# A change to a kernel

A Trainium2 kernel in Tile. Each change is traced through the code before it is run; then its result is given, and at the end why.

## The inputs

From the reference program:

~~~python
kernel_name = 'mk_gnn_preln_d1_gnn_r32_7f1e64'
_drawn_inputs = setup_inputs
def setup_inputs(seed: int=0):
    np.random.seed(seed)
    _w = jnp.asarray
    def _rec_inputs():
        import jax
        import jax.numpy as jnp
        _gk = jax.random.key(seed)
        x = -0.0003929 + 0.9999 * jax.random.normal(jax.random.fold_in(_gk, 1), (512, 1024), jnp.float32)
        _s = jax.random.randint(jax.random.fold_in(_gk, 2), (4096,), 0, 512, jnp.int32)
        _d = jax.random.randint(jax.random.fold_in(_gk, 3), (4096,), 0, 512, jnp.int32)
        _loop = jnp.arange(512, dtype=jnp.int32)
        src = jnp.concatenate([_s, _d, _loop])
        dst = jnp.concatenate([_d, _s, _loop])
        _o = jnp.argsort(dst, stable=True)
        src = src[_o]
        dst = dst[_o]
        return (x, src, dst)
    x, src, dst = _rec_inputs()
    def _L0_gnn_setup():
        import jax, jax.numpy as jnp
        import numpy as np
        NH, NO = (128, 384)
        N = NH + NO
        E_HH, E_OO, E_HO = (256, 1280, 512)
        E = E_HH + E_OO + E_HO
        D = 1024
        key = jax.random.key(seed)
        ks = jax.random.split(key, 12)
        w = lambda k, s: jax.random.normal(k, s, jnp.float32) * 0.02
        return {'n_f': jax.random.normal(ks[0], (N, D), jnp.float32), 'W_hh': w(ks[1], (2 * D, D)), 'b_hh': jnp.zeros((D,), jnp.float32), 'W_oo': w(ks[2], (2 * D, D)), 'b_oo': jnp.zeros((D,), jnp.float32), 'W_ho': w(ks[3], (2 * D, D)), 'b_ho': jnp.zeros((D,), jnp.float32), 'W_a': w(ks[4], (D, 1)), 'b_a': jnp.zeros((1,), jnp.float32), 'W_hn': w(ks[5], (2 * D, D)), 'b_hn': jnp.zeros((D,), jnp.float32), 'W_on': w(ks[6], (2 * D, D)), 'b_on': jnp.zeros((D,), jnp.float32), 'edge_src': jax.random.randint(ks[7], (E,), 0, N, jnp.int32), 'edge_dst': jax.random.randint(ks[8], (E,), 0, N, jnp.int32)}
    _L0_gnn_all = _L0_gnn_setup()
    _L0_gnn_in = {k: v for k, v in _L0_gnn_all.items() if k in ('W_hh', 'b_hh', 'W_oo', 'b_oo', 'W_ho', 'b_ho', 'W_a', 'b_a', 'W_hn', 'b_hn', 'W_on', 'b_on')}
    del _L0_gnn_all
    return {'x': x, 'src': src, 'dst': dst, 'L0_gnn_W_hh': _L0_gnn_in['W_hh'], 'L0_gnn_b_hh': _L0_gnn_in['b_hh'], 'L0_gnn_W_oo': _L0_gnn_in['W_oo'], 'L0_gnn_b_oo': _L0_gnn_in['b_oo'], 'L0_gnn_W_ho': _L0_gnn_in['W_ho'], 'L0_gnn_b_ho': _L0_gnn_in['b_ho'], 'L0_gnn_W_a': _L0_gnn_in['W_a'], 'L0_gnn_b_a': _L0_gnn_in['b_a'], 'L0_gnn_W_hn': _L0_gnn_in['W_hn'], 'L0_gnn_b_hn': _L0_gnn_in['b_hn'], 'L0_gnn_W_on': _L0_gnn_in['W_on'], 'L0_gnn_b_on': _L0_gnn_in['b_on']}
def setup_inputs(seed=0):
    import zlib
    import numpy as np
    out = dict(_drawn_inputs(seed))
    spreads = {'L0_gnn_b_hh': (0.0, 2.0),
     'L0_gnn_b_oo': (0.0, 2.0),
     'L0_gnn_b_ho': (0.0, 0.8),
     'L0_gnn_b_hn': (0.0, 0.1),
     'L0_gnn_b_on': (0.0, 0.1)}
    factors = {'L0_gnn_W_hh': 8.0, 'L0_gnn_W_oo': 8.0, 'L0_gnn_W_ho': 6.667, 'L0_gnn_W_a': 6.285}
    for name, (base, spread) in spreads.items():
        noise = np.random.default_rng([zlib.crc32(name.encode()), seed]).standard_normal(out[name].shape)
        drawn = base * np.exp(spread * noise) if base else spread * noise
        out[name] = jnp.asarray(drawn.astype(out[name].dtype))
    for name, factor in factors.items():
        out[name] = (out[name] * factor).astype(out[name].dtype)
    return out
~~~

## The kernel

This version passes the check below. Parts that the changes do not touch are left out, as marked.

~~~python
from collections import deque
from contextlib import ExitStack
import concourse.bass as bass
import concourse.tile as tile
from concourse import bass_isa, mybir
from concourse._compat import with_exitstack
from concourse.masks import make_identity
F32 = mybir.dt.float32
F32R = mybir.dt.float32r
BF16 = mybir.dt.bfloat16
F16 = mybir.dt.float16
I32 = mybir.dt.int32
AF = mybir.ActivationFunctionType
ALU = mybir.AluOpType
AX = mybir.AxisListType
PSUM = bass.MemoryType.PSUM
# ... lines 17 to 27 stand in the diff
    for c in range(2):
        nc.vector.bn_stats(out=st[:, c], in_=xt[:, c * (D // 2):(c + 1) * (D // 2)])
    mv = pool.tile([P, 2], F32, name=f"{tag}_mv")
    nc.vector.bn_aggr(out=mv, in_=st)
    v = pool.tile([P, 4], F32, name=f"{tag}_rs")
    nc.vector.tensor_scalar(v[:, 0:1], mv[:, 1:2], EPS, None, op0=ALU.add)
    nc.scalar.activation(v[:, 3:4], v[:, 0:1], AF.Sqrt)
    nc.vector.reciprocal(v[:, 1:2], v[:, 3:4])
    nc.vector.tensor_tensor(v[:, 2:3], v[:, 1:2], v[:, 1:2], ALU.mult)
    nc.vector.tensor_scalar(v[:, 2:3], v[:, 2:3], v[:, 0:1], -0.5, op0=ALU.mult, op1=ALU.mult)
    nc.vector.tensor_scalar(v[:, 2:3], v[:, 2:3], 1.5, v[:, 1:2], op0=ALU.add, op1=ALU.mult)
    nc.vector.tensor_scalar(v[:, 3:4], mv[:, 0:1], v[:, 2:3], -1.0, op0=ALU.mult, op1=ALU.mult)
    nc.scalar.activation(out, xt, AF.Relu, bias=v[:, 3:4], scale=v[:, 2:3])
def general_path(tc, x, src, dst, W, b, w_a, b_a, out):
    nc = tc.nc
    N, D = x.shape
    P = 128
    KD = D // P
    MT = N // P
    NT = src.shape[0] // P
    H = 512
    NH = D // H
    types = [("hh", 0, 2), ("oo", 2, 12), ("ho", 12, NT)]
    kinds = {}
    for t, lo, hi in types:
        for j in range(lo, hi):
            kinds[j] = t
    with ExitStack() as ctx:
        cp = ctx.enter_context(tc.tile_pool(name="ge_c", bufs=1))
        wp = ctx.enter_context(tc.tile_pool(name="ge_w", bufs=1))
        wk = ctx.enter_context(tc.tile_pool(name="ge_k", bufs=2))
        ps = ctx.enter_context(tc.tile_pool(name="ge_p", bufs=2, space=PSUM))
        pa = ctx.enter_context(tc.tile_pool(name="ge_a", bufs=1, space=PSUM))
        ident = cp.tile([P, P], F32, name="ge_ident")
        make_identity(nc, ident)
# ... lines 63 to 69 left out
        wab = cp.tile([P, D], F32, name="ge_wa")
        nc.sync.dma_start(out=wab, in_=w_a.rearrange("d o -> o d").to_broadcast([P, D]))
# ... lines 72 to 74 left out
        for name, ap in (("s", src), ("d", dst)):
# ... lines 76 to 80 left out
            nc.tensor.transpose(pt[:, :NT], row, ident[:NT, :NT])
# ... lines 82 to 86 left out
        src_f, src_i = idx["s"]
        dst_f, dst_i = idx["d"]
        h = cp.tile([P, MT, D], F32, name="ge_h")
        hT = cp.tile([P, KD, N], F32, name="ge_hT")
        for m in range(MT):
            xt = wk.tile([P, D], F32, name="ge_x")
            nc.sync.dma_start(out=xt, in_=x[m * P:(m + 1) * P])
            layernorm_relu(nc, wk, xt, h[:, m], "ge")
            for k in range(KD):
                pt = ps.tile([P, H], F32, name="ge_mm")
                nc.tensor.transpose(pt[:, :P], h[:, m, k * P:(k + 1) * P], ident)
                nc.scalar.copy(hT[:, k, m * P:(m + 1) * P], pt[:, :P])
        def half_product(lhsT, w_top, bias, put, ms):
            for n in range(NH):
                wt = wp.tile([P, KD, H], F32, name="ge_wt")
# ... lines 102 to 106 left out
                for m in ms:
                    pt = ps.tile([P, H], F32, name="ge_mm")
                    for k in range(KD):
                        nc.tensor.matmul(pt, lhsT[:, k, m * P:(m + 1) * P], wt[:, k], start=(k == 0),
                                         stop=(k == KD - 1 and bias is None))
# ... lines 112 to 115 left out
        for t, _, _ in types:
            for part in range(2):
                tab = tc.dram_tile([N, D], F32, name=f"ge_t_{t}{part}")
                tabs[t, part] = tab
                def put(m, n, pt, tab=tab):
                    o = wk.tile([P, H], F32, name="ge_o")
                    nc.scalar.copy(o, pt)
                    nc.scalar.dma_start(out=tab[m * P:(m + 1) * P, n * H:(n + 1) * H], in_=o)
                half_product(hT, W[t][part * D:(part + 1) * D], b[t] if part else None, put, range(MT))
# ... lines 125 to 127 left out
        for j in range(NT):
            a = wk.tile([P, D], F32, name="ge_ga")
            nc.gpsimd.indirect_dma_start(out=a, out_offset=None, in_=tabs[kinds[j], 0],
                                         in_offset=bass.IndirectOffsetOnAxis(ap=src_i[:, j:j + 1], axis=0))
            c = wk.tile([P, D], F32, name="ge_gb")
            nc.gpsimd.indirect_dma_start(out=c, out_offset=None, in_=tabs[kinds[j], 1],
                                         in_offset=bass.IndirectOffsetOnAxis(ap=dst_i[:, j:j + 1], axis=0))
# ... lines 135 to 141 left out
        M = cp.tile([P, N], F32, name="ge_M")
        nc.gpsimd.partition_all_reduce(M, R, P, bass_isa.ReduceOp.max)
        nc.vector.tensor_scalar(M, M, LOW / 2, None, op0=ALU.max)
        mat_ps = pa.tile([P, MT, N], F32, name="ge_mat")
        for j in range(NT):
            pen = wk.tile([P, N], F32, name="ge_pen")
            nc.vector.tensor_scalar(pen, iota, dst_f[:, j:j + 1], LOW, op0=ALU.not_equal, op1=ALU.mult)
            nc.vector.scalar_tensor_tensor(pen, pen, L[:, j:j + 1], M, op0=ALU.add, op1=ALU.subtract)
            ex = wk.tile([P, N], F32, name="ge_ex")
            nc.scalar.activation(ex, pen, AF.Exp)
            oh = wk.tile([P, N], F32, name="ge_oh")
            nc.vector.tensor_scalar(oh, iota, src_f[:, j:j + 1], None, op0=ALU.is_equal)
            for s in range(MT):
                nc.tensor.matmul(mat_ps[:, s], oh[:, s * P:(s + 1) * P], ex, start=(j == 0), stop=(j == NT - 1))
        mat = cp.tile([P, MT, N], F32, name="ge_mats")
        for s in range(MT):
            nc.vector.tensor_copy(mat[:, s], mat_ps[:, s])
        rden = cp.tile([P, MT], F32, name="ge_rden")
        for m in range(MT):
            pt = ps.tile([P, H], F32, name="ge_mm")
            for s in range(MT):
                nc.tensor.matmul(pt[:, :1], mat[:, s, m * P:(m + 1) * P], onec, start=(s == 0), stop=(s == MT - 1))
            nc.vector.tensor_scalar(rden[:, m:m + 1], pt[:, :1], 0.5, None, op0=ALU.max)
        nc.vector.reciprocal(rden, rden)
        zT = cp.tile([P, KD, N], F32, name="ge_zT")
        for k in range(KD):
            pt = ps.tile([P, H], F32, name="ge_mm")
            for s in range(MT):
                nc.tensor.matmul(pt, h[:, s, k * P:(k + 1) * P], mat[:, s], start=(s == 0), stop=(s == MT - 1))
            nc.vector.tensor_copy(zT[:, k], pt)
        top = cp.tile([P, MT, D], F32, name="ge_top")
        for t, ms in (("hn", range(0, 1)), ("on", range(1, MT))):
            def put_top(m, n, pt):
                nc.scalar.copy(top[:, m, n * H:(n + 1) * H], pt)
            half_product(hT, W[t][:D], b[t], put_top, ms)
            def put_out(m, n, pt):
# ... lines 178 to 181 left out
                xt = wk.tile([P, H], F32, name="ge_xo")
                nc.sync.dma_start(out=xt, in_=x[m * P:(m + 1) * P, cols])
                nc.vector.scalar_tensor_tensor(o, o, 0.0, xt, op0=ALU.max, op1=ALU.add)
                nc.scalar.dma_start(out=out[m * P:(m + 1) * P, cols], in_=o)
            half_product(zT, W[t][D:], None, put_out, ms)
def fast_path(tc, x, src, dst, W, b, w_a, b_a, out):
    nc = tc.nc
    N, D = x.shape
    P = 128
    KD = D // P
    MT = N // P
    NT = src.shape[0] // P
    H = 512
    NH = D // H
    WD = 64
    groups = [("hh", 0, 2)] + [("oo", 2 + 5 * i, 7 + 5 * i) for i in range(2)] + \
             [("ho", 12 + 7 * i, 19 + 7 * i) for i in range(8)]
    NG = len(groups)
    GM = 7
    first = {"hh": 0, "oo": 1, "ho": 3}
    BI = {t: i for i, t in enumerate(b)}
    ctx = ExitStack()
    with ctx:
        pool = lambda name, bufs, **k: ctx.enter_context(tc.tile_pool(name=name, bufs=bufs, **k))
        cp = pool("c", 1)
        wp = pool("w", NPIECE)
# ... lines 208 to 215 stand in the diff
        a_tab = {("ho", n): tc.dram_tile([N, H], F32, name=f"a_ho{n}") for n in range(NH)}
# ... lines 217 to 238 stand in the diff
                s = start and k == 0
# ... lines 240 to 245 stand in the diff
            nc.sync.dma_start(out=xts[m], in_=x[m * P:(m + 1) * P])
        rows = {}
        for name, ap in (("d", dst), ("s", src)):
            r = cp.tile([NT, P], I32, name=f"{name}_ri")
            nc.scalar.dma_start(out=r, in_=ap.rearrange("(j p) -> j p", p=P))
            rows[name] = r
        ident = cp.tile([P, P], F32, name="ident")
# ... lines 253 to 262 stand in the diff
                    nc.tensor.transpose(pt[:, i], h[:, (4 * c + i) * P:(4 * c + i + 1) * P], ident)
# ... lines 264 to 274 stand in the diff
            nc.vector.tensor_copy(f, rows[name])
            rf[name] = f
        d16 = cp.tile([NT, P], F16, name="d16")
        nc.vector.tensor_copy(d16, rows["d"])
        nc.scalar.dma_start(out=dst_row, in_=d16)
        mnx = cp.tile([NT, 2], F32, name="mnx")
        nc.vector.tensor_reduce(mnx[:, 0:1], rf["d"], axis=AX.X, op=ALU.min)
        nc.vector.tensor_reduce(mnx[:, 1:2], rf["d"], axis=AX.X, op=ALU.max)
        pt = pd.tile([P, 4, P], F32, name="pd")
        nc.tensor.transpose(pt[:, 0, :NT], rf["d"], ident[:NT, :NT])
        nc.tensor.transpose(pt[:, 1, :NT], rf["s"], ident[:NT, :NT])
        for i in range(2):
            nc.tensor.matmul(pt[:, 2 + i, :NT], mnx[:, i:i + 1].to_broadcast([NT, P]), ident[:NT, :NT],
                             start=True, stop=True)
# ... lines 289 to 292 left out
        src_i = cp.tile([P, NT], I32, name="src_i")
        nc.vector.tensor_copy(src_i, src_f)
# ... lines 295 to 298 left out
        for t, g0, ng, j0, nt in (("hh", 0, 1, 0, 2), ("oo", 1, 2, 2, 5), ("ho", 3, 8, 12, 7)):
            v = mm[:, :, j0:j0 + ng * nt].rearrange("p a (g t) -> p a g t", t=nt)
            nc.vector.tensor_reduce(base[:, g0:g0 + ng], v[:, 0], axis=AX.X, op=ALU.min)
            nc.vector.tensor_reduce(last[:, g0:g0 + ng], v[:, 1], axis=AX.X, op=ALU.max)
        nc.vector.tensor_scalar(base, base, float(N - WD), None, op0=ALU.min)
        nc.vector.tensor_tensor(last, last, base, ALU.subtract)
        flag = cp.tile([P, 1], F32, name="flag")
        nc.vector.tensor_reduce(flag, last, axis=AX.X, op=ALU.max)
        nc.vector.tensor_scalar(flag, flag, float(WD), None, op0=ALU.is_ge)
# ... lines 308 to 312 left out
        regs = [nc.values_load(ints[0:1, g:g + 1], engines=[mybir.EngineType.DVE, mybir.EngineType.Activation],
                               min_val=0, max_val=N - WD,
                               skip_runtime_bounds_check_because="the value is clamped to its range on chip")
                for g in range(NG)]
        rel = cp.tile([P, NT], F32, name="rel")
        for g, (t, j0, j1) in enumerate(groups):
            nc.vector.tensor_scalar(rel[:, j0:j1], dst_f[:, j0:j1], base[:, g:g + 1], None, op0=ALU.subtract)
        iota = cp.tile([P, WD], F32, name="iota")
        nc.gpsimd.iota(iota, pattern=[[1, WD]], base=0, channel_multiplier=0, allow_small_or_imprecise_dtypes=True)
        iota_n = cp.tile([P, N], F16, name="iota_n")
        nc.gpsimd.iota(iota_n, pattern=[[1, N]], base=0, channel_multiplier=0, allow_small_or_imprecise_dtypes=True)
        pmod = cp.tile([P, 1], F32, name="pmod")
        nc.gpsimd.iota(pmod, pattern=[[0, 1]], base=0, channel_multiplier=1, allow_small_or_imprecise_dtypes=True)
        over = cp.tile([P, 1], F32, name="over")
        nc.vector.tensor_scalar(over, pmod, float(WD), -float(WD), op0=ALU.is_ge, op1=ALU.mult)
        nc.vector.tensor_tensor(pmod, pmod, over, ALU.add)
        npwin = cp.tile([P, NG], F32, name="npwin")
        nc.vector.tensor_scalar(npwin, base, pmod, -1.0, op0=ALU.add, op1=ALU.mult)
        wab = cp.tile([P, D], F32, name="wab")
# ... lines 332 to 337 stand in the diff
            nc.scalar.dma_start(out=braw[i:i + 1], in_=b[t][None, :])
        bhl = cp.tile([WD, D], F32R, name="bhl")
        nc.vector.memset(bhl.bitcast(F32), 0.0)
        nc.scalar.copy(bhl[0:NB], braw)
        nc.vector.tensor_tensor(bhl[32:32 + NB], braw, bhl[0:NB].bitcast(F32), ALU.subtract)
        row32 = cp.tile([WD, 1], F32, name="row32")
        nc.vector.tensor_scalar(row32, pmod[0:WD], 32.0, -32.0, op0=ALU.is_ge, op1=ALU.mult)
        nc.vector.tensor_tensor(row32, row32, pmod[0:WD], ALU.add)
        sel = cp.tile([WD, NB, P], F32R, name="sel")
        for i in range(NB):
            nc.vector.tensor_scalar(sel[:, i], row32.to_broadcast([WD, P]), float(i), None, op0=ALU.is_equal)
        neg = cp.tile([P, P], F32R, name="neg")
        nc.vector.tensor_scalar(neg, ident, -1.0, None, op0=ALU.mult)
        def add_bias(pt, t, n, M=P, start=True, stop=False):
            nc.tensor.matmul(pt, sel[:, BI[t], :M], bhl[:, n * H:(n + 1) * H], start=start, stop=stop)
        M_row = cp.tile([P, N], F32, name="M_row")
        nc.vector.memset(M_row, LOW / 2)
        mat = cp.tile([P, MT, N], F32, name="mat")
        nc.gpsimd.memset(mat, 0.0)
        L = cp.tile([P, NH, NT], F32, name="L")
        nc.vector.memset(L[:, 1], 0.0)
        ectx = ExitStack()
        with ectx:
            epool = lambda name, bufs: ectx.enter_context(tc.tile_pool(name=name, bufs=bufs))
# ... lines 362 to 401 stand in the diff
                    k = (j1 - j0) * P
                    r = op.tile([P, GM * P], F16, name="dstb", bufs=1)
                    nc.sync.dma_start(out=r[:, :k], in_=dst_row[j0:j1].rearrange("(o j) p -> o (j p)", o=1)
                                      .to_broadcast([P, k]))
                    o = op.tile([P, GM * P], F32R, name="ohT")
                    nc.scalar.activation(r[:, :k], r[:, :k], AF.Abs, bias=npwin[:, g:g + 1])
                    nc.scalar.activation(o[:, :k], r[:, :k], AF.Relu, bias=1.0, scale=-1.0)
                    ohT[g, n] = o
                return ohT[g, n][:, (j - j0) * P:(j - j0 + 1) * P]
            def score(pt, cols, j, n):
                nc.vector.scalar_tensor_tensor(pt, pt, 0.0, wab[:, cols], op0=ALU.max, op1=ALU.mult,
                                               accum_out=L[:, n, j:j + 1])
            def gather(a, tab, j):
                nc.gpsimd.indirect_dma_start(out=a, out_offset=None, in_=tab,
                                             in_offset=bass.IndirectOffsetOnAxis(ap=src_i[:, j:j + 1], axis=0))
            def edges_ho(pair, n):
                a = ap_.tile([P, 2, H], F32, name="A")
                pt = pe.tile([P, 2, H], F32, name="pe")
                for i, (g, j) in enumerate(pair):
# ... lines 421 to 426 stand in the diff
            def edges_oo(g, j):
                a = ap_.tile([P, 2, H], F32, name="A")
                pt = pe.tile([P, 2, H], F32, name="pe")
# ... lines 430 to 447 stand in the diff
                Lg = sp.tile([P, GM], F32, name="Lg")
                nc.vector.scalar_tensor_tensor(Lg[:, :nt], L[:, 0, j0:j1], bab, L[:, 1, j0:j1], op0=ALU.add, op1=ALU.add)
                pen = sp.tile([P, GM, WD], F32, name="pen")
                nc.vector.tensor_tensor(pen[:, :nt], iota[:, None, :].to_broadcast([P, nt, WD]),
                                        rel[:, j0:j1, None].to_broadcast([P, nt, WD]), ALU.not_equal)
                T = sp.tile([P, GM, WD], F32, name="T", bufs=2)
                for i in range(nt):
                    nc.scalar.activation(T[:, i], pen[:, i], AF.Identity, bias=Lg[:, i:i + 1], scale=LOW)
                mx = sp.tile([P, WD], F32, name="mx")
                nc.vector.tensor_reduce(mx, T[:, :nt].rearrange("p t w -> p w t"), axis=AX.X, op=ALU.max)
# ... lines 458 to 470 stand in the diff
                oh = []
                for j in range(j0, j1):
# ... lines 473 to 479 stand in the diff
                                         parts[:, i].rearrange("p k w -> p (k w)"), start=(i == 0), stop=(i == nt - 1))
                mw = mat[:, :, win]
# ... lines 482 to 572 stand in the diff
            lo = mp.tile([P, N], F32R, name=f"ml{s}")
            nc.scalar.copy(hi, mat[:, s])
            nc.vector.tensor_tensor(lo, mat[:, s], hi.bitcast(F32), ALU.subtract)
            matr[0].append(hi)
            matr[1].append(lo)
# ... lines 578 to 584 stand in the diff
        nc.vector.tensor_scalar(rden, pt[:, :, 0], UP / 2, None, op0=ALU.max)
        nc.vector.reciprocal(rden, rden)
        zTh = big.tile([P, KD, N], F32R, name="hTh")
        zTl = big.tile([P, KD, N], F32R, name="hTl")
        for k in range(KD):
            pt = pd.tile([P, H], F32, name="pd")
            cols = slice((k % 4) * P, (k % 4 + 1) * P)
            for s in range(MT):
                hh, hl = hu[0][s][:, k // 4, cols], hu[1][s][:, k // 4, cols]
                nc.tensor.matmul(pt, hh, matr[0][s], start=(s == 0), stop=False)
                nc.tensor.matmul(pt, hh, matr[1][s], start=False, stop=False)
                nc.tensor.matmul(pt, hl, matr[0][s], start=False, stop=(s == MT - 1))
            nc.scalar.copy(zTh[:, k], pt)
            nc.vector.tensor_tensor(zTl[:, k], pt, zTh[:, k].bitcast(F32), ALU.subtract)
        def end(m, n, pt):
            cols = slice(n * H, (n + 1) * H)
            tt = fp.tile([P, H], F32, name="tt")
            nc.sync.dma_start(out=tt, in_=top_tab[m * P:(m + 1) * P, cols])
            xt = fp.tile([P, H], F32, name="xt")
            nc.sync.dma_start(out=xt, in_=x[m * P:(m + 1) * P, cols])
            nc.vector.scalar_tensor_tensor(tt, pt, rden[:, m:m + 1], tt, op0=ALU.mult, op1=ALU.add)
            nc.vector.scalar_tensor_tensor(tt, tt, 0.0, xt, op0=ALU.max, op1=ALU.add)
            nc.sync.dma_start(out=out[m * P:(m + 1) * P, cols], in_=tt)
        pts = [t[:, i] for t in (pe.tile([P, 2, H], F32, name="pe") for _ in range(2)) for i in range(2)]
        for k in range(KD):
            for m in range(MT):
                his, los = bot["hn" if m == 0 else "on", 0]
                zh, zl = zTh[:, k, m * P:(m + 1) * P], zTl[:, k, m * P:(m + 1) * P]
                nc.tensor.matmul(pts[m], zh, his[k // 2][:, k % 2], start=(k == 0), stop=False)
                nc.tensor.matmul(pts[m], zh, los[k // 2][:, k % 2], start=False, stop=False)
                nc.tensor.matmul(pts[m], zl, his[k // 2][:, k % 2], start=False, stop=(k == KD - 1))
        for m in range(MT):
# ... lines 617 to 624 stand in the diff
def gnn_kernel(ctx, tc, x, src, dst, W_hh, b_hh, W_oo, b_oo, W_ho, b_ho, W_a, b_a, W_hn, b_hn, W_on, b_on, out):
    W = {"hh": W_hh, "oo": W_oo, "ho": W_ho, "hn": W_hn, "on": W_on}
    b = {"hh": b_hh, "oo": b_oo, "ho": b_ho, "hn": b_hn, "on": b_on}
    flag_d = fast_path(tc, x, src, dst, W, b, W_a, b_a, out)
    nc = tc.nc
    fc = ctx.enter_context(tc.tile_pool(name="flag", bufs=1))
    fl = fc.tile([1, 1], I32, name="fl")
    nc.sync.dma_start(out=fl, in_=flag_d)
    wide = nc.values_load(fl[0:1, 0:1], min_val=0, max_val=1,
                          skip_runtime_bounds_check_because="the value is a comparison's")
    with tc.If(wide != 0):
        general_path(tc, x, src, dst, W, b, W_a, b_a, out)
_INS = ["x", "src", "dst", "L0_gnn_W_hh", "L0_gnn_b_hh", "L0_gnn_W_oo", "L0_gnn_b_oo", "L0_gnn_W_ho", "L0_gnn_b_ho",
        "L0_gnn_W_a", "L0_gnn_b_a", "L0_gnn_W_hn", "L0_gnn_b_hn", "L0_gnn_W_on", "L0_gnn_b_on"]
_OUTS = [((512, 1024), "float32")]
def kernel(**inputs):
    import numpy as _np
    import concourse.bacc as _bacc
    from concourse.bass_utils import run_bass_kernel_spmd as _run
    nc = _bacc.Bacc("TRN2", target_bir_lowering=False, num_devices=1)
    arrays, args = {}, []
    for name in _INS:
        a = _np.ascontiguousarray(inputs[name])
        n = f"in_{name}_dram"
        args.append(nc.dram_tensor(n, a.shape, mybir.dt.from_np(a.dtype), kind="ExternalInput").ap())
        arrays[n] = a
    for i, (shape, dt) in enumerate(_OUTS):
        args.append(nc.dram_tensor(f"out_{i}_dram", shape, mybir.dt.from_np(_np.dtype(dt)),
                                   kind="ExternalOutput").ap())
    with tile.TileContext(nc, **TCARGS) as tc:
        gnn_kernel(tc, *args)
# ... lines 656 to 659 left out
~~~

## The check

Each version is built for the chip and then run in the instruction-level simulator with its race detector on. The run must end, and the outputs must be finite and agree with the reference within bounds. A version can fail by a data race, a semaphore race, a deadlock, NaN or inf, wrong values, a read of memory that it has not written, or a refusal by the build. The simulator fills memory that was never written with NaN and refuses most reads of bytes that still belong to an earlier tile. Tile gives a tile its slot at its first write; tiles of one tag take their slots in the order in which the code first writes them, while other ready work may be reordered; a deadlock over slots is found when the kernel is built.

## Change 1, to the kernel above

~~~diff
--- before.py
+++ after.py
@@ -17,11 +17,14 @@
 TCARGS = dict(schedule_with_timeline_sim=True)
 LOW = -1.0e38
 EPS = 1e-5
-NPIECE = 18
-RATE = 5
+NPIECE = 16
+LEAD = 1.2
+MAT_AFTER = 14.0
+EDGE_COST = 2.5
+STEP = 0.648
 UP = 2.0 ** 15
 FIRST_POOL = (2,)
-ZONE_POOL = [(1, 3)] * 4 + [(1,)] * 4 + [(1, 3)] * 7
+ZONE_POOL = [(1, 2, 3)] * 15
 def layernorm_relu(nc, pool, xt, out, tag):
     P, D = xt.shape
     st = pool.tile([P, 2, 6], F32, name=f"{tag}_st")
@@ -208,8 +211,7 @@
         rp = pool("raw", 3)
         big = pool("big", 1)
         pd = pool("pd", 2, space=PSUM)
-        pe = pool("pe", 2, space=PSUM)
-        pm = pool("pm", 1, space=PSUM)
+        pe = pool("pe", 3, space=PSUM)
         h_tab = tc.dram_tile([N, D], F32, name="h_tab")
         top_tab = tc.dram_tile([N, D], F32, name="top_tab")
         dst_row = tc.dram_tile([NT, P], F16, name="dst_row")
@@ -217,22 +219,22 @@
         a_oo = tc.dram_tile([N, D], F32, name="a_oo")
         for n in range(NH):
             a_tab["oo", n] = a_oo[:, n * H:(n + 1) * H]
-        def load_unit(rows, on_pool):
+        def load_unit(rows, on_pool, pool=None):
             his, los = [], []
             for i in range(KD // 2):
                 raw = rp.tile([P, 2, H], F32, name="raw")
                 nc.sync.dma_start(out=raw, in_=rows(i))
-                hi = wp.tile([P, 2, H], F32R, name="piece")
-                lo = wp.tile([P, 2, H], F32R, name="piece")
+                hi = (pool or wp).tile([P, 2, H], F32R, name="piece")
+                lo = (pool or wp).tile([P, 2, H], F32R, name="piece")
                 nc.scalar.copy(hi, raw)
                 eng = nc.gpsimd if i in on_pool else nc.vector
                 eng.tensor_tensor(lo, raw, hi.bitcast(F32), ALU.subtract)
                 his.append(hi)
                 los.append(lo)
             return his, los
-        def load_w(t, part, n, on_pool=(0, 1, 2, 3)):
+        def load_w(t, part, n, on_pool, pool=None):
             w = W[t][part * D:(part + 1) * D, n * H:(n + 1) * H].rearrange("(i k p) n -> i p k n", k=2, p=P)
-            return load_unit(lambda i: w[i], on_pool)
+            return load_unit(lambda i: w[i], on_pool, pool)
         def product(pt, lh, ll, unit, start=True, stop=True):
             his, los = unit
             for k in range(KD):
@@ -240,6 +242,8 @@
                 nc.tensor.matmul(pt, lh(k), his[k // 2][:, k % 2], start=s, stop=False)
                 nc.tensor.matmul(pt, lh(k), los[k // 2][:, k % 2], start=False, stop=False)
                 nc.tensor.matmul(pt, ll(k), his[k // 2][:, k % 2], start=False, stop=(stop and k == KD - 1))
+                yield STEP
+        ctx.enter_context(tc.manual_schedule(engines={mybir.EngineType.PE}))
         xts = []
         for m in range(MT):
             xts.append(wp.tile([P, D], F32, name="piece"))
@@ -253,10 +257,12 @@
         make_identity(nc, ident)
         hTh = big.tile([P, KD, N], F32R, name="hTh")
         hTl = big.tile([P, KD, N], F32R, name="hTl")
-        def ln_tile(m, xt):
+        def ln_tile(m):
             h = wp.tile([P, D], F32, name="piece")
-            layernorm_relu(nc, cp, xt, h, f"ln{m}")
+            layernorm_relu(nc, cp, xts[m], h, f"ln{m}")
             nc.scalar.dma_start(out=h_tab[m * P:(m + 1) * P], in_=h)
+            return h
+        def transpose_tile(m, h):
             for c in range(2):
                 pt = pe.tile([P, 2, 4, P], F32, name="pe")[:, 0]
                 for i in range(4):
@@ -264,11 +270,10 @@
                 hi = hTh[:, 4 * c:4 * c + 4, m * P:(m + 1) * P]
                 nc.scalar.copy(hi, pt)
                 nc.vector.tensor_tensor(hTl[:, 4 * c:4 * c + 4, m * P:(m + 1) * P], pt, hi.bitcast(F32), ALU.subtract)
-        ln_tile(0, xts[0])
+        hs_nat = [ln_tile(0)]
         unit = {}
         unit["ho", 0, 0] = load_w("ho", 0, 0, FIRST_POOL)
-        for m in range(1, MT):
-            ln_tile(m, xts[m])
+        hs_nat += [ln_tile(m) for m in range(1, MT)]
         rf = {}
         for name in ("d", "s"):
             f = cp.tile([NT, P], F32, name=f"{name}_rf")
@@ -332,6 +337,7 @@
         nc.scalar.dma_start(out=wab, in_=w_a.rearrange("d o -> o d").to_broadcast([P, D]))
         bab = cp.tile([P, 1], F32, name="bab")
         nc.scalar.dma_start(out=bab, in_=b_a[None, :].to_broadcast([P, 1]))
+        transpose_tile(0, hs_nat[0])
         NB = len(b)
         braw = rp.tile([NB, D], F32, name="raw")
         for t, i in BI.items():
@@ -362,40 +368,80 @@
             ap_ = epool("A", 3)
             tp = epool("t", 1)
             bp = epool("B", 8)
-            hwp = epool("hw", 1)
+            hwp = epool("hw", 2)
             op = epool("o", 2)
             sp = epool("s", 1)
             qp = epool("q", 4)
-            def window_product(t, n, g0, ng, bw):
+            clock = {"pe": 0.0, "dve": 0.0}
+            later, queue, bw, hw, ohT, ended, waiting = [], deque(), {}, {}, {}, set(), []
+            def put_off(after, f):
+                later.append((clock["pe"] + after, f))
+            def between():
+                while True:
+                    due = [x for x in later if x[0] <= clock["pe"]]
+                    if due:
+                        later.remove(due[0])
+                        due[0][1]()
+                    elif queue and clock["dve"] <= clock["pe"] + LEAD:
+                        f, cost = queue.popleft()
+                        clock["dve"] = max(clock["dve"], clock["pe"]) + cost
+                        f()
+                    else:
+                        return
+            def run(steps):
+                for cost in steps:
+                    clock["pe"] += cost
+                    between()
+            def windows(g0, ng, n):
+                if g0 >= first["ho"] or n == 0:
+                    lt = []
+                    for s, hT in enumerate((hTh, hTl)):
+                        w = hwp.tile([P, KD, P], F32R, name=f"hw{s}")
+                        for i in range(ng):
+                            nc.scalar.copy(w[:, :, i * WD:(i + 1) * WD],
+                                           hT[:, :, bass.ds(regs[g0 + i], WD)].bitcast(F32))
+                        lt.append(w)
+                    hw[g0] = lt
+                return hw[g0]
+            def window_product(t, n, g0, ng):
                 M = ng * WD
-                lt = []
-                for s, hT in enumerate((hTh, hTl)):
-                    w = hwp.tile([P, KD, P], F32R, name=f"hw{s}")
-                    for i in range(ng):
-                        nc.scalar.copy(w[:, :, i * WD:(i + 1) * WD],
-                                       hT[:, :, bass.ds(regs[g0 + i], WD)].bitcast(F32))
-                    lt.append(w)
+                lt = windows(g0, ng, n)
                 pt = pd.tile([P, H], F32, name="pd")
                 add_bias(pt[:M], t, n, M)
-                product(pt[:M], lambda k: lt[0][:, k, :M], lambda k: lt[1][:, k, :M], unit[t, 1, n], start=False)
+                yield from product(pt[:M], lambda k: lt[0][:, k, :M], lambda k: lt[1][:, k, :M], unit[t, 1, n],
+                                   start=False)
                 half = [slice(i * WD, (i + 1) * WD) for i in range(2)]
                 for i in range(ng):
                     w = bp.tile([P, H], F32R, name="bw")
                     nc.scalar.copy(w[half[i]], pt[half[i]])
                     bw[g0 + i, n] = w
-                for i in range(ng):
+                def lower(i):
                     w = bw[g0 + i, n]
-                    nc.tensor.matmul(pt[:M], neg[half[i], :M], w[half[i]], start=False, stop=True, skip_group_check=True)
+                    nc.tensor.matmul(pt[:M], neg[half[i], :M], w[half[i]], start=False, stop=True,
+                                     skip_group_check=True)
                     nc.scalar.copy(w[half[1 - i]], pt[half[i]])
+                    if i + 1 < ng:
+                        put_off(2.0, lambda: lower(i + 1))
+                    else:
+                        for g in range(g0, g0 + ng):
+                            if t == "ho" or (t == "oo" and n == NH - 1):
+                                push(g, n)
+                put_off(2.0, lambda: lower(0))
             def table_product(t, n, m):
                 pt = pd.tile([P, H], F32, name="pd")
-                product(pt, lambda k: hTh[:, k, m * P:(m + 1) * P], lambda k: hTl[:, k, m * P:(m + 1) * P],
-                        unit[t, 0, n])
+                yield from product(pt, lambda k: hTh[:, k, m * P:(m + 1) * P], lambda k: hTl[:, k, m * P:(m + 1) * P],
+                                   unit[t, 0, n])
                 o = tp.tile([P, H], F32, name="to")
                 nc.scalar.copy(o, pt)
                 nc.sync.dma_start(out=a_tab[t, n][m * P:(m + 1) * P], in_=o)
-            bw = {}
-            ohT = {}
+            def top_product(t, n, m):
+                pt = pd.tile([P, H], F32, name="pd")
+                add_bias(pt, t, n)
+                yield from product(pt, lambda k: hTh[:, k, m * P:(m + 1) * P], lambda k: hTl[:, k, m * P:(m + 1) * P],
+                                   unit[t, 0, n], start=False)
+                o = tp.tile([P, H], F32, name="to")
+                nc.scalar.copy(o, pt)
+                nc.sync.dma_start(out=top_tab[m * P:(m + 1) * P, n * H:(n + 1) * H], in_=o)
             def onehot_T(g, j, n):
                 t, j0, j1 = groups[g]
                 if (g, n) not in ohT:
@@ -421,6 +467,7 @@
                     gather(a[:, i], a_tab["ho", n], j)
                 for i, (g, j) in enumerate(pair):
                     nc.tensor.matmul(pt[:, i], onehot_T(g, j, n), bw[g, n], start=True, stop=True)
+                clock["pe"] += 0.43
                 nc.vector.tensor_tensor(pt, pt, a, ALU.add)
                 for i, (g, j) in enumerate(pair):
                     score(pt[:, i], slice(n * H, (n + 1) * H), j, n)
@@ -430,18 +477,22 @@
                 gather(a.rearrange("p k n -> p (k n)"), a_oo, j)
                 for n in range(NH):
                     nc.tensor.matmul(pt[:, n], onehot_T(g, j, 0), bw[g, n], start=True, stop=True)
+                clock["pe"] += 0.43
                 nc.vector.tensor_tensor(pt, pt, a, ALU.add)
                 score(pt.rearrange("p k n -> p (k n)"), slice(0, D), j, 0)
-            def edges_hh(n):
+            def product_hh(n):
                 pt = pe.tile([P, 2, H], F32, name="pe")
                 for j in range(2):
                     e = slice(j * P, (j + 1) * P)
-                    product(pt[:, j], lambda k: hs[0][k // 4][:, k % 4, e], lambda k: hs[1][k // 4][:, k % 4, e],
-                            unit["hh", 0, n], stop=False)
+                    yield from product(pt[:, j], lambda k: hs[0][k // 4][:, k % 4, e],
+                                       lambda k: hs[1][k // 4][:, k % 4, e], unit["hh", 0, n], stop=False)
                     nc.tensor.matmul(pt[:, j], onehot_T(0, j, 0), bw[0, n], start=False, stop=True)
                 for j in range(2):
                     score(pt[:, j], slice(n * H, (n + 1) * H), j, n)
-            def finish(g):
+                clock["dve"] += 1.2
+                if n == NH - 1:
+                    finish(0)
+            def softmax(g):
                 t, j0, j1 = groups[g]
                 nt = j1 - j0
                 win = bass.ds(regs[g], WD)
@@ -458,13 +509,13 @@
                 mg = sp.tile([P, WD], F32, name="mg")
                 nc.gpsimd.partition_all_reduce(mg, mx, P, bass_isa.ReduceOp.max)
                 nc.vector.tensor_tensor(mg, mg, M_row[:, win], ALU.max)
-                fac = sp.tile([P, WD], F32, name="fac")
+                fac = sp.tile([P, WD], F32, name="fac", bufs=2)
                 nc.vector.tensor_tensor(fac, M_row[:, win], mg, ALU.subtract)
                 nc.scalar.activation(fac, fac, AF.Exp)
                 nc.vector.tensor_copy(M_row[:, win], mg)
                 nc.vector.tensor_tensor(T[:, :nt], T[:, :nt], mg[:, None, :].to_broadcast([P, nt, WD]), ALU.subtract)
                 nc.scalar.activation(T[:, :nt], T[:, :nt], AF.Exp)
-                parts = sp.tile([P, GM, 2, WD], F16, name="parts")
+                parts = sp.tile([P, GM, 2, WD], F16, name="parts", bufs=2)
                 nc.scalar.activation(parts[:, :nt, 0], T[:, :nt], AF.Copy, scale=UP)
                 nc.vector.scalar_tensor_tensor(parts[:, :nt, 1], T[:, :nt], UP, parts[:, :nt, 0],
                                                op0=ALU.mult, op1=ALU.subtract)
@@ -473,7 +524,12 @@
                     o = qp.tile([P, N], F16, name="oh", bufs=GM)
                     nc.vector.tensor_scalar(o, iota_n, src_f[:, j:j + 1], None, op0=ALU.is_equal)
                     oh.append(o)
-                pt = pm.tile([P, MT, 2 * WD], F32, name="pm")
+                return oh, parts, fac
+            def spread(g, oh, parts, fac):
+                t, j0, j1 = groups[g]
+                nt = j1 - j0
+                win = bass.ds(regs[g], WD)
+                pt = pd.tile([P, MT, 2 * WD], F32, name="pd")
                 for s in range(MT):
                     for i in range(nt):
                         nc.tensor.matmul(pt[:, s], oh[i][:, s * P:(s + 1) * P],
@@ -482,91 +538,83 @@
                 nc.vector.tensor_tensor(mw, mw, fac[:, None, :].to_broadcast([P, MT, WD]), ALU.mult)
                 for i in range(2):
                     nc.vector.tensor_tensor(mw, mw, pt[:, :, i * WD:(i + 1) * WD], ALU.add)
-            queue = deque()
-            def work(k):
-                for _ in range(min(k, len(queue))):
-                    queue.popleft()()
-            waiting = []
+                clock["pe"] += 0.066 * MT * nt
+            def finish(g):
+                args = softmax(g)
+                put_off(MAT_AFTER, lambda: spread(g, *args))
             def push(g, n):
                 t, j0, j1 = groups[g]
                 for j in range(j0, j1):
                     if t == "oo":
-                        queue.append(lambda g=g, j=j: edges_oo(g, j))
+                        queue.append((lambda g=g, j=j: edges_oo(g, j), 2.3))
                         continue
                     waiting.append((g, j))
                     if len(waiting) == 2:
-                        queue.append(lambda p=tuple(waiting), n=n: edges_ho(p, n))
+                        queue.append((lambda p=tuple(waiting), n=n: edges_ho(p, n), EDGE_COST))
                         if n == NH - 1:
                             for q, _ in waiting:
                                 if q not in ended and (q < g or j == j1 - 1):
                                     ended.add(q)
-                                    queue.append(lambda q=q: finish(q))
+                                    queue.append((lambda q=q: finish(q), 5.5))
                         waiting.clear()
                 if t == "oo":
-                    queue.append(lambda g=g: finish(g))
-            ended = set()
+                    queue.append((lambda g=g: finish(g), 4.5))
+            def hh_sources():
+                hsrc, out_ = [], ([], [])
+                for j in range(2):
+                    hg = rp.tile([P, D], F32, name="raw")
+                    gather(hg, h_tab, j)
+                    hsrc.append(hg)
+                for c in range(2):
+                    for s in range(2):
+                        out_[s].append(wp.tile([P, 4, 2 * P], F32R, name="piece"))
+                def transpose(c, j):
+                    pt = pe.tile([P, 2, 4, P], F32, name="pe")[:, 0]
+                    for k in range(4):
+                        nc.tensor.transpose(pt[:, k], hsrc[j][:, (4 * c + k) * P:(4 * c + k + 1) * P], ident)
+                    hi = out_[0][c][:, :, j * P:(j + 1) * P]
+                    nc.scalar.copy(hi, pt)
+                    nc.vector.tensor_tensor(out_[1][c][:, :, j * P:(j + 1) * P], pt, hi.bitcast(F32), ALU.subtract)
+                for i in range(4):
+                    put_off(4.0 + 2 * i, lambda i=i: transpose(i // 2, i % 2))
+                return out_
             plan = [("ho", 0, 0), ("ho", 1, 0), ("ho", 0, 1), ("ho", 1, 1), ("oo", 0, 0), ("oo", 0, 1),
-                    ("oo", 1, 0), ("oo", 1, 1), ("hh", 1, 0), ("hh", 0, 0), ("hh", 1, 1), ("hh", 0, 1),
+                    ("oo", 1, 0), ("oo", 1, 1), ("hh", 1, 0), ("hh", 1, 1), ("hh", 0, 0), ("hh", 0, 1),
                     ("hn", 0, 0), ("on", 0, 0), ("hn", 0, 1), ("on", 0, 1)]
+            hu = None
             for i, (t, part, n) in enumerate(plan):
+                if i == 6:
+                    hs = hh_sources()
                 if i + 1 < len(plan):
                     unit[plan[i + 1]] = load_w(*plan[i + 1], ZONE_POOL[i])
-                if i == 4:
-                    hsrc = []
-                    for j in range(2):
-                        hg = rp.tile([P, D], F32, name="raw")
-                        nc.gpsimd.indirect_dma_start(
-                            out=hg, out_offset=None, in_=h_tab,
-                            in_offset=bass.IndirectOffsetOnAxis(ap=src_i[:, j:j + 1], axis=0))
-                        hsrc.append(hg)
-                    hs = ([], [])
-                    for c in range(2):
-                        for s in range(2):
-                            hs[s].append(wp.tile([P, 4, 2 * P], F32R, name="piece"))
-                        for j in range(2):
-                            pt = pe.tile([P, 2, 4, P], F32, name="pe")[:, 0]
-                            for k in range(4):
-                                nc.tensor.transpose(pt[:, k], hsrc[j][:, (4 * c + k) * P:(4 * c + k + 1) * P], ident)
-                            hi = hs[0][c][:, :, j * P:(j + 1) * P]
-                            nc.scalar.copy(hi, pt)
-                            nc.vector.tensor_tensor(hs[1][c][:, :, j * P:(j + 1) * P], pt, hi.bitcast(F32), ALU.subtract)
+                    clock["dve"] += 1.14 * (4 - len(ZONE_POOL[i]))
+                else:
+                    hu = load_unit(lambda i: h_tab[i * P:(i + 1) * P].rearrange("p (k n) -> p k n", k=2), (1, 3))
                 if t in ("hn", "on"):
                     for m in (range(0, 1) if t == "hn" else range(1, MT)):
-                        pt = pd.tile([P, H], F32, name="pd")
-                        add_bias(pt, t, n)
-                        product(pt, lambda k: hTh[:, k, m * P:(m + 1) * P], lambda k: hTl[:, k, m * P:(m + 1) * P],
-                                unit[t, 0, n], start=False)
-                        o = tp.tile([P, H], F32, name="to")
-                        nc.scalar.copy(o, pt)
-                        nc.sync.dma_start(out=top_tab[m * P:(m + 1) * P, n * H:(n + 1) * H], in_=o)
-                        work(RATE)
+                        run(top_product(t, n, m))
                 elif t == "hh" and part == 0:
-                    edges_hh(n)
-                    if n == NH - 1:
-                        queue.append(lambda: finish(0))
-                    work(RATE)
+                    run(product_hh(n))
                 elif part == 0:
                     for m in range(MT):
-                        table_product(t, n, m)
-                        work(RATE)
+                        if i == 0 and m + 1 < MT:
+                            put_off(STEP * 5.5, lambda m=m: transpose_tile(m + 1, hs_nat[m + 1]))
+                        run(table_product(t, n, m))
                 else:
                     ng = sum(1 for g in groups if g[0] == t)
                     for g0 in range(0, ng, 2):
-                        c = min(2, ng - g0)
-                        window_product(t, n, first[t] + g0, c, bw)
-                        for i in range(c):
-                            if t == "ho" or (t == "oo" and n == NH - 1):
-                                push(first[t] + g0 + i, n)
-                        work(RATE)
-            work(len(queue))
-            print('FREE', tile.free_sbuf_bytes_per_partition(tc))
+                        run(window_product(t, n, first[t] + g0, min(2, ng - g0)))
+            while queue or later:
+                clock["pe"] += 0.5
+                between()
+            print("FREE", tile.free_sbuf_bytes_per_partition(tc), clock)
         fp = ctx.enter_context(tc.tile_pool(name="f", bufs=3))
         mp = ctx.enter_context(tc.tile_pool(name="m", bufs=1))
-        hu = load_unit(lambda i: h_tab[i * P:(i + 1) * P].rearrange("p (k n) -> p k n", k=2), (1, 3))
+        w2 = ctx.enter_context(tc.tile_pool(name="w2", bufs=8))
         bot = {}
         for n in range(NH):
-            for t in ("hn", "on"):
-                bot[t, n] = load_w(t, 1, n, (1, 3))
+            bot["hn", n] = load_w("hn", 1, n, (1, 3))
+            bot["on", n] = load_w("on", 1, n, (1, 3), w2)
         matr = ([], [])
         for s in range(MT):
             hi = mp.tile([P, N], F32R, name=f"mh{s}")
@@ -578,7 +626,7 @@
         onec = cp.tile([P, 1], F32, name="onec")
         nc.vector.memset(onec, 1.0)
         rden = cp.tile([P, MT], F32, name="rden")
-        pt = pm.tile([P, MT, 2], F32, name="pm")
+        pt = pd.tile([P, MT, 2], F32, name="pd")
         for m in range(MT):
             for s in range(MT):
                 nc.tensor.matmul(pt[:, m, :1], mat[:, s, m * P:(m + 1) * P], onec, start=(s == 0), stop=(s == MT - 1))
@@ -617,8 +665,8 @@
             end(m, 0, pts[m])
         for m in range(MT):
             pt = pd.tile([P, H], F32, name="pd")
-            product(pt, lambda k: zTh[:, k, m * P:(m + 1) * P], lambda k: zTl[:, k, m * P:(m + 1) * P],
-                    bot["hn" if m == 0 else "on", 1])
+            run(product(pt, lambda k: zTh[:, k, m * P:(m + 1) * P], lambda k: zTl[:, k, m * P:(m + 1) * P],
+                    bot["hn" if m == 0 else "on", 1]))
             end(m, 1, pt)
     return flag_d
 @with_exitstack
~~~

### Trace

1. Hunks in order.
- Constants: `NPIECE` 18 to 16, `LEAD`, `MAT_AFTER`, `EDGE_COST`, `STEP`; `ZONE_POOL` becomes 15 triples.
- PSUM: `pe` goes from 2 to 3 buffers and `pm` goes away.
- `load_unit`/`load_w` take a pool. `product` becomes a generator yielding `STEP`. `tc.manual_schedule` is entered for PE.
- Layer norm and transposes are split into `ln_tile` and `transpose_tile`.
- `hwp` gets 2 buffers. `clock`, `later`, `queue`, `between`, `run` choose where edge work lands.
- `lower(i)`, `spread` and the `hh` transposes are put off; `fac` and `parts` get 2 buffers; `spread` uses tag `pd`.
- `plan` swaps two `hh` entries; `hu` loads at the last plan entry.
- The tail adds pool `w2` and runs its last products through `run`.

2. PSUM space. `pd` holds 2 KiB tiles, 2 banks. `pe` holds `[P, 2, H]` F32, 2 banks times 3, so 6. The total is 8 of 8. The `spread` tile `[P, MT, 2 * WD]` is 4*128*4 = 2048 bytes, one bank. This fits.

3. SBUF growth in the edge phase. `hw0`/`hw1` add 2*4096 = 8192 bytes, `NPIECE` returns 8192, `fac` adds 256 and `parts` 1792. Net growth is 2048 bytes. Some `cp` tiles stand in lines left out. With `NT` = 68 the visible tiles come to roughly: `wp` 65536, `rp` 12288, `big` 32768, `cp` about 28900, and edge pools 12288 + 2048 + 16384 + 16384 + 8960 + 10016 + 7168 = 73248. That is about 212740 against about 212800 (the Trainium skill's SBUF page gives 224 KiB less a 16 KiB scratch). It is tight, but no overflow is shown. Later, `f` + `m` + `w2` = 61440 stay below the released 73248.

4. Start-up order of `piece`. Four `xts`, one `h`, eight pieces of unit 0 and three `h` make 16, which are all the slots. Unit 1 takes slots freed by `xts` and by transposed `h`. `transpose_tile(m + 1)` runs about 3.6 into table product `m`, so `hTh` columns for `m + 1` are written before that product reads them. Closed by `put_off(STEP * 5.5, ...)`, since a product lasts 8*0.648 = 5.184.

5. Does the fixed PE order meet the `bw` slots? `bp = epool("B", 8)`, one tile per `(g, n)`. The eight `ho` groups at `n` = 0 fill all 8 slots. Each `n` = 1 tile needs one of those released, and a release needs the edge matmul `onehot_T(g, j, n), bw[g, n]` of that group's last tile. On PE, `lower(i)` reads `bw[g0 + i, n]`. So each `n` = 1 `lower` must come after the old edges in PE order. The order is computed by `clock`, so it can be run by hand.

6. Clock, beginning. Plan 0: 32 steps, pe = 20.736, no edges. Each plan entry but the last adds 1.14*(4-3) to dve. Plan 1, first product ends at 25.92. `put_off(2.0)` is due at 27.92, so `lower(0)` runs at 28.512; `lower(1)` is due at 30.512 and runs at 31.104. It pushes two groups, 7 pairs. Pair 1 issues there: dve = 31.104 + 2.5 = 33.604, pe = 31.534. From here dve stays ahead of pe, because a backlog always remains. Hence pair n issues once pe reaches 33.604 + 2.5*(n-2) + 1.14*(later plan entries) - 1.2.

7. Clock, middle. Plan 1 ends at pe = 44.05 with 6 pairs issued. Plan 2 has four table products; threshold 46.04 and then every 2.5 gives 10 more, so 16 issued at pe = 16 - 4 = 12 products: 12*5.184 + 16*0.43 = 69.09. Plan 3 starts. Its first product ends near 75.13 with 18 issued; `lower` for groups 0 and 1 needs 14 tiles, 7 pairs, satisfied. The second needs 28 tiles, 14 pairs, against 20 issued. The third needs 42 tiles, 21 pairs, against 23 issued.

8. Clock, last window product of plan 3. Its end: 16*5.184 + 25*0.43 = 82.944 + 10.75 = 93.694, with 25 pairs issued (pair 26 would need 94.684). Plan 4 adds 1.14 to dve, so pairs 26, 27, 28 need pe ≥ 95.824, 98.324, 100.824. `lower(0)` is due at 95.694. Steps 94.342, 94.99, 95.638, 96.286: it runs at 96.286. It reads the seventh group's new tile, which needs 49 old tiles; 25 pairs cover 50. Satisfied. `lower(1)` is due at 98.286. Pair 26 moves pe to 96.716; steps 97.364, 98.012, 98.66. At 98.66 `between` serves `due` before `queue`, so `lower(1)` is traced now, before pairs 27 and 28.

9. What does that `lower(1)` need? It reads `bw[10, 1]`, the 16th `bw` tile. Slots held at that point: `bw[10, 0]`, whose tiles 50 to 56 end in pair 28, and seven `n` = 1 tiles of groups 3 to 9. None of the seven has been used by an edge, because the queue is first in, first out and pair 28 comes first. All 8 are held. The ACT copy `nc.scalar.copy(w[half[i]], pt[half[i]])` for `bw[10, 1]` therefore waits for pair 28's matmul. That matmul stands on PE after `lower(1)`, whose `nc.tensor.matmul(pt[:M], neg[half[i], :M], w[half[i]], ...)` waits for the copy. PE is under `manual_schedule`, so the pair may not overtake it. This is a closed cycle. The margin is about 2.2 in clock units, several steps, and the arithmetic is exact because dve never falls behind pe.

10. Correction to step 7: the 12 products there are plans 0, 1 and 2 at four each; the figure 69.09 stands.

11. Other places. The same pressure returns for the `hh` windows, whose `bw` tiles 21 and 22 need five and six `n` = 1 `ho` groups finished early, with finishes costing 5.5 each. `spread` also takes a `pd` slot; if it is traced between a window product and its last `lower`, and the next product holds the other `pd` slot, both `pd` slots are held by work later on PE. Both would be further cycles, met after step 9. The order of `spread` calls follows the finishes, so `mat` scaling by `fac` stays consistent.

12. Weighing. Space is tight but not shown to overflow. The cycle in step 9 is fixed by the program's own clock and holds on every schedule that keeps PE in traced order. The one doubt is how strictly `manual_schedule` holds that order, since its code is not printed. The forecast is a deadlock over `bw` slots, found at build.

Verdict before the run: it deadlocks (chance of passing: 14 in 100).

### Result

The version deadlocked.

~~~text
DeadlockException: Deadlock detected!
Tile pen_1832 (needed by I-1833, InstTensorTensor from kernel.py::502) is waiting for a slot of tag 'pen' (without tag= or offset=, a tile's tag is its name) of pool 's' (bufs=1); all of that tag's slots are held by pen_1629.
Tile oh_1856 (needed by I-1857, InstTensorScalarPtr from kernel.py::525) is waiting for a slot of tag 'oh' (without tag= or offset=, a tile's tag is its name) of pool 'q' (bufs=7); all of that tag's slots are held by oh_1653, oh_1655, oh_1657, oh_1659, oh_1661, oh_1663, oh_1665.
Tile bw_1405 (needed by I-1406, InstTensorCopy from kernel.py::416) is waiting for a slot of tag 'bw' (without tag= or offset=, a tile's tag is its name) of pool 'B' (bufs=8); all of that tag's slots are held by bw_1182, bw_1184, bw_1248, bw_1250, bw_1332, bw_1334, bw_1403, bw_808.
Tile dstb_1903 (needed by I-1904, InstDMACopy from kernel.py::450) is waiting for a slot of tag 'dstb' (without tag= or offset=, a tile's tag is its name) of pool 'o' (bufs=1); all of that tag's slots are held by dstb_1605.
Tile A_1518 (needed by I-1522, InstDMACopy from kernel.py::461) is waiting for a slot of tag 'A' (without tag= or offset=, a tile's tag is its name) of pool 'A' (bufs=3); all of that tag's slots are held by A_1446, A_1470, A_1496.
Tile ohT_1607 (needed by I-1609, InstActivation from kernel.py::454) is waiting for a slot of tag 'ohT' (without tag= or offset=, a tile's tag is its name) of pool 'o' (bufs=2); all of that tag's slots are held by ohT_1393, ohT_1528.
Tile piece_1690 (needed by I-1692, InstTensorCopy from kernel.py::229) is waiting for a slot of tag 'piece' (without tag= or offset=, a tile's tag is its name) of pool 'w' (bufs=16); all of that tag's slots are held by piece_1097, piece_1098, piece_1103, piece_1104, piece_1109, piece_1110, piece_1115, piece_1116, piece_1409, piece_1410, piece_1415, piece_1416, piece_1421, piece_1422, piece_1427, piece_1428.
[cut]
~~~

## Trying a fix

Step 9 names it: `bw_1405` is `bw[10, 1]`, and the eight holders are likely `bw[10, 0]` as `bw_808` plus seven newer tiles. The guard traces the releasing edges before `lower`; step 11's `pd` cycle is closed too. The message is cut.

~~~diff
--- before.py
+++ after.py
@@ -375,16 +375,19 @@
             clock = {"pe": 0.0, "dve": 0.0}
             later, queue, bw, hw, ohT, ended, waiting = [], deque(), {}, {}, {}, set(), []
-            def put_off(after, f):
-                later.append((clock["pe"] + after, f))
+            lowering = set()
+            def put_off(after, f, takes_pd=False):
+                later.append((clock["pe"] + after, f, takes_pd))
+            def issue():
+                f, cost = queue.popleft()
+                clock["dve"] = max(clock["dve"], clock["pe"]) + cost
+                f()
             def between():
                 while True:
-                    due = [x for x in later if x[0] <= clock["pe"]]
+                    due = [x for x in later if x[0] <= clock["pe"] and not (x[2] and lowering)]
                     if due:
                         later.remove(due[0])
                         due[0][1]()
                     elif queue and clock["dve"] <= clock["pe"] + LEAD:
-                        f, cost = queue.popleft()
-                        clock["dve"] = max(clock["dve"], clock["pe"]) + cost
-                        f()
+                        issue()
                     else:
                         return
@@ -412,4 +415,6 @@
                                    start=False)
                 half = [slice(i * WD, (i + 1) * WD) for i in range(2)]
+                while len(bw) + ng > 8:
+                    issue()
                 for i in range(ng):
                     w = bp.tile([P, H], F32R, name="bw")
@@ -424,7 +429,9 @@
                         put_off(2.0, lambda: lower(i + 1))
                     else:
+                        lowering.discard(g0)
                         for g in range(g0, g0 + ng):
                             if t == "ho" or (t == "oo" and n == NH - 1):
                                 push(g, n)
+                lowering.add(g0)
                 put_off(2.0, lambda: lower(0))
             def table_product(t, n, m):
@@ -468,4 +475,6 @@
                 for i, (g, j) in enumerate(pair):
                     nc.tensor.matmul(pt[:, i], onehot_T(g, j, n), bw[g, n], start=True, stop=True)
+                    if j == groups[g][2] - 1:
+                        del bw[g, n]
                 clock["pe"] += 0.43
                 nc.vector.tensor_tensor(pt, pt, a, ALU.add)
@@ -542,5 +551,5 @@
             def finish(g):
                 args = softmax(g)
-                put_off(MAT_AFTER, lambda: spread(g, *args))
+                put_off(MAT_AFTER, lambda: spread(g, *args), True)
             def push(g, n):
                 t, j0, j1 = groups[g]
~~~

Before each window takes `bw` slots, queued edges are traced until at most eight tiles are live, so every release precedes its `lower` on PE. A `spread` waits while a `lower` is pending, keeping its list position and hence the order on `mat`. No space is added. The remaining risk is the tight SBUF total, or another slot cycle over `piece`, `ohT` or `pe` that the first deadlock hid; hand counts show none. Chance of passing: 77 in 100.

The patched version passed the check.

The pass confirms that tracing queued edges before new `bw` tiles are made cures the fault; the patched version was not run on a chip. The `spread` hold was not tested alone and is unproven; it also delays `spread` behind a `lower` where `product_hh` follows, which takes no `pd` slot. Some of the placement of edges and `spread` by `clock` is given up. The literal 8 must follow `epool("B", 8)`.

## Why change 1 failed

The deciding rule is read from the code and borne out by the runs: a slot is freed after its tile's last use, and PE keeps its traced order under `tc.manual_schedule`, whose own code is not printed. An edge that frees a slot must be traced before the first matmul that waits on the new tile.

Here that matmul is already `lower(0)`, not only `lower(1)`. It writes `pt[:M]`, both halves, so it must follow the copy of `pt[half[1]]` into the sixteenth tile.

In the old kernel `work(RATE)`, with `RATE = 5`, traced all 28 n = 0 pairs by the second table product of `("ho", 0, 1)`, before any n = 1 tile was made. It also emitted each such matmul straight after its copies and had no `manual_schedule` line.

On a chip. The build stops while the instructions are being ordered, so no program exists and nothing reaches a chip.

The trace in hindsight. The forecast was right, and the dependence in step 5 and the slot count in step 9 decided it: the seven new tiles, the one old tile and the sixteenth waiting match the message.

Step 8 is false at "needs 49 old tiles; 25 pairs cover 50. Satisfied". `lower(0)` also waits for the copy into the sixteenth tile, so it needs all 56 old tiles, 28 pairs. The cycle thus closes at `lower(0)`, at 96.286, before pair 26; the trace placed it one `lower` late. Step 9's margin of about 2.2 shares that error: from 96.286 to pair 28's threshold at 100.824 it is about 4.5. Step 4's "about 3.6" is only the due time; the transpose runs at the sixth step, 3.888 into the product, which is still before its end. The held `A_1446` supports the earlier point.

The result supports `manual_schedule` holding the order, which step 12 doubted: if pair 28 could overtake `lower(0)`, this cycle would not close. Step 3 rested partly on left-out tiles. Step 11's further cycles were never seen in a run by themselves; the patched version guards against both, by the count of `bw` entries, which covers the `hh` windows, and by the hold on `spread`.

To carry over. When a change fixes the PE order and puts off matmuls, check, for each reused slot whose release waits on PE work, such as those of `bw`, whether that work is traced before the first matmul that waits on the new tile, including a wait through an overwrite of the PSUM tile that a copy into the new tile reads.
